# A change to a kernel

A Trainium2 kernel in Tile for eight cores. Each change is traced through the code before it is run; then its result is given, and at the end why.

## The reference

~~~python
import numpy as np
import jax
import jax.numpy as jnp
def _softmax(x, axis=-1):
    return jax.nn.softmax(x, axis=axis)
def _gelu(x):
    return jax.nn.gelu(x, approximate=True)
def _silu(x):
    return jax.nn.silu(x)
def _sigmoid(x):
    return jax.nn.sigmoid(x)
def _layernorm(x, axis=-1, eps=1e-05):
    m = jnp.mean(x, axis=axis, keepdims=True)
    v = jnp.var(x, axis=axis, keepdims=True)
    return (x - m) / jnp.sqrt(v + eps)
def _scatter_add(tgt, idx, src, axis=0):
    return tgt.at[idx].add(src)
def _segment_sum(src, seg, n):
    return jax.ops.segment_sum(src, seg, n)
kernel_name = 'mk_xattn_ffn_d1_seqx_r4_040e11'
def setup_float32(seed: int=0):
    np.random.seed(seed)
    _w = jnp.asarray
    def _rec_inputs():
        import jax
        import jax.numpy as jnp
        _rk = jax.random.key(0)
        x = -0.0002928 + 1 * jax.random.normal(jax.random.fold_in(_rk, 1), (128, 128, 256), jnp.float32)
        _lenS = 128 - jax.random.randint(jax.random.fold_in(_rk, 7), (128,), 0, max(1, 128 // 4) + 1, jnp.int32)
        _lenS2 = 128 - jax.random.randint(jax.random.fold_in(_rk, 8), (128,), 0, max(1, 128 // 4) + 1, jnp.int32)
        _ctx_1024P = jax.random.normal(jax.random.fold_in(_rk, 11), (128, 16, 256), jnp.float32)
        _ctx_1024c = jax.random.dirichlet(jax.random.fold_in(_rk, 511), 0.3 * jnp.ones((16,), jnp.float32), (128, 128))
        _ctx_1024t = jnp.einsum('bsk,bkd->bsd', _ctx_1024c, _ctx_1024P)
        _ctx_1024t = _ctx_1024t * jax.lax.rsqrt(jnp.mean(jnp.square(_ctx_1024t)) + 1e-12) * 0.953939
        ctx_1024 = 4.13588e-05 + 0.999923 * (_ctx_1024t + 0.3 * jax.random.normal(jax.random.fold_in(_rk, 611), (128, 128, 256), jnp.float32))
        return (x, ctx_1024)
    x, ctx_1024 = _rec_inputs()
    def _L0_xattn_setup():
        import jax, jax.numpy as jnp
        import numpy as np
        HIDDEN = 256
        NUM_HEADS = 16
        HEAD_DIM = HIDDEN // NUM_HEADS
        SCALE = 1.0 / float(np.sqrt(HEAD_DIM))
        key = jax.random.key(0)
        ks = jax.random.split(key, 10)
        B, SQ, SKV = (2, 512, 1024)
        init = 0.02
        return {'query_states': jax.random.normal(ks[0], (B, SQ, HIDDEN), dtype=jnp.float32), 'key_value_states': jax.random.normal(ks[1], (B, SKV, HIDDEN), dtype=jnp.float32), 'Wq': jax.random.normal(ks[2], (HIDDEN, HIDDEN), dtype=jnp.float32) * init, 'bq': jnp.zeros((HIDDEN,), dtype=jnp.float32), 'Wk': jax.random.normal(ks[3], (HIDDEN, HIDDEN), dtype=jnp.float32) * init, 'bk': jnp.zeros((HIDDEN,), dtype=jnp.float32), 'Wv': jax.random.normal(ks[4], (HIDDEN, HIDDEN), dtype=jnp.float32) * init, 'bv': jnp.zeros((HIDDEN,), dtype=jnp.float32), 'Wo': jax.random.normal(ks[5], (HIDDEN, HIDDEN), dtype=jnp.float32) * init, 'bo': jnp.zeros((HIDDEN,), dtype=jnp.float32)}
    _L0_xattn_all = _L0_xattn_setup()
    _L0_xattn_in = {k: v for k, v in _L0_xattn_all.items() if k in ('Wq', 'bq', 'Wk', 'bk', 'Wv', 'bv', 'Wo', 'bo')}
    del _L0_xattn_all
    def _L0_ffn_setup():
        import jax, jax.numpy as jnp
        import numpy as np
        B, K, D = (128, 32, 256)
        E = 32
        H = int(D * 0.25)
        def _rsqrt_uniform(key, shape, d):
            bound = d ** (-0.5)
            return jax.random.uniform(key, shape, jnp.float32, -bound, bound)
        key = jax.random.key(0)
        ks = jax.random.split(key, 7)
        return {'x': jax.random.normal(ks[0], (B, K, D), jnp.float32), 'router_w': _rsqrt_uniform(ks[1], (E, D), D), 'router_b': _rsqrt_uniform(ks[2], (E,), D), 'weights1': _rsqrt_uniform(ks[3], (E, D, H), H), 'bias1': _rsqrt_uniform(ks[4], (E, H), H), 'weights2': _rsqrt_uniform(ks[5], (E, H, D), D), 'bias2': _rsqrt_uniform(ks[6], (E, D), D)}
    _L0_ffn_all = _L0_ffn_setup()
    _L0_ffn_in = {k: v for k, v in _L0_ffn_all.items() if k in ('router_w', 'router_b', 'weights1', 'bias1', 'weights2', 'bias2')}
    del _L0_ffn_all
    return {'x': x, 'ctx_1024': ctx_1024, 'L0_xattn_Wq': _L0_xattn_in['Wq'], 'L0_xattn_bq': _L0_xattn_in['bq'], 'L0_xattn_Wk': _L0_xattn_in['Wk'], 'L0_xattn_bk': _L0_xattn_in['bk'], 'L0_xattn_Wv': _L0_xattn_in['Wv'], 'L0_xattn_bv': _L0_xattn_in['bv'], 'L0_xattn_Wo': _L0_xattn_in['Wo'], 'L0_xattn_bo': _L0_xattn_in['bo'], 'L0_ffn_router_w': _L0_ffn_in['router_w'], 'L0_ffn_router_b': _L0_ffn_in['router_b'], 'L0_ffn_weights1': _L0_ffn_in['weights1'], 'L0_ffn_bias1': _L0_ffn_in['bias1'], 'L0_ffn_weights2': _L0_ffn_in['weights2'], 'L0_ffn_bias2': _L0_ffn_in['bias2']}
def reference_float32(x, ctx_1024, L0_xattn_Wq, L0_xattn_bq, L0_xattn_Wk, L0_xattn_bk, L0_xattn_Wv, L0_xattn_bv, L0_xattn_Wo, L0_xattn_bo, L0_ffn_router_w, L0_ffn_router_b, L0_ffn_weights1, L0_ffn_bias1, L0_ffn_weights2, L0_ffn_bias2):
    import jax
    import jax.numpy as jnp
    def _L0_xattn_ref(query_states, key_value_states, Wq, bq, Wk, bk, Wv, bv, Wo, bo):
        import jax, jax.numpy as jnp
        import numpy as np
        HIDDEN = 256
        NUM_HEADS = 16
        HEAD_DIM = HIDDEN // NUM_HEADS
        SCALE = 1.0 / float(np.sqrt(HEAD_DIM))
        B, SQ, _ = query_states.shape
        _, SKV, _ = key_value_states.shape
        q = query_states @ Wq.T + bq
        k = key_value_states @ Wk.T + bk
        v = key_value_states @ Wv.T + bv
        q = q.reshape(B, SQ, NUM_HEADS, HEAD_DIM).transpose(0, 2, 1, 3) * SCALE
        k = k.reshape(B, SKV, NUM_HEADS, HEAD_DIM).transpose(0, 2, 1, 3)
        v = v.reshape(B, SKV, NUM_HEADS, HEAD_DIM).transpose(0, 2, 1, 3)
        scores = jnp.einsum('bhqd,bhkd->bhqk', q, k)
        attn = jax.nn.softmax(scores, axis=-1)
        ctx = jnp.einsum('bhqk,bhkd->bhqd', attn, v)
        ctx = ctx.transpose(0, 2, 1, 3).reshape(B, SQ, HIDDEN)
        return ctx @ Wo.T + bo
    def _L0_ffn_ref(x, router_w, router_b, weights1, bias1, weights2, bias2):
        import jax, jax.numpy as jnp
        import numpy as np
        B, K, D = (128, 32, 256)
        E = 32
        H = int(D * 0.25)
        def _rsqrt_uniform(key, shape, d):
            bound = d ** (-0.5)
            return jax.random.uniform(key, shape, jnp.float32, -bound, bound)
        b, k, d = x.shape
        x_flat = x.reshape(-1, d)
        n = x_flat.shape[0]
        logits = x_flat @ router_w.T + router_b
        routed_idx = jnp.argmax(logits, axis=-1)
        def expert_mlp(w1, b1, w2, b2):
            h = jax.nn.relu(x_flat @ w1 + b1)
            return jax.nn.relu(h @ w2 + b2)
        y_all = jax.vmap(expert_mlp)(weights1, bias1, weights2, bias2)
        out_flat = y_all[routed_idx, jnp.arange(n)]
        return out_flat.reshape(b, k, d)
    x = x + _L0_xattn_ref(_layernorm(x, axis=-1), ctx_1024, L0_xattn_Wq, L0_xattn_bq, L0_xattn_Wk, L0_xattn_bk, L0_xattn_Wv, L0_xattn_bv, L0_xattn_Wo, L0_xattn_bo)
    x = x + _L0_ffn_ref(_layernorm(x, axis=-1), L0_ffn_router_w, L0_ffn_router_b, L0_ffn_weights1, L0_ffn_bias1, L0_ffn_weights2, L0_ffn_bias2)
    return x
_drawn_inputs = setup_float32
def setup_float32(seed=0):
    import zlib
    import numpy as np
    out = dict(_drawn_inputs(seed))
    spreads = {'L0_xattn_bq': (0.0, 0.8),
     'L0_xattn_bk': (0.0, 0.8),
     'L0_xattn_bv': (0.0, 0.1),
     'L0_xattn_bo': (0.0, 0.1)}
    factors = {'L0_xattn_Wq': 6.776, 'L0_xattn_Wk': 6.384, 'L0_ffn_bias1': 5.772}
    for name, (base, spread) in spreads.items():
        noise = np.random.default_rng([zlib.crc32(name.encode()), seed]).standard_normal(out[name].shape)
        drawn = base * np.exp(spread * noise) if base else spread * noise
        out[name] = jnp.asarray(drawn.astype(out[name].dtype))
    for name, factor in factors.items():
        out[name] = (out[name] * factor).astype(out[name].dtype)
    return out
def setup_inputs():
    return {k: jnp.asarray(v).astype(jnp.bfloat16) for k, v in setup_float32(0).items()}
def reference(**inputs):
    out = reference_float32(**{k: v.astype(jnp.float32) for k, v in inputs.items()})
    return jax.tree.map(lambda v: v.astype(jnp.bfloat16), out)
~~~

## The kernel

This version passes the check below. Parts that the changes do not touch are left out, as marked.

~~~python
import contextlib
import numpy as np
import ml_dtypes
import concourse.bass as bass
import concourse.tile as tile
from concourse import mybir
from concourse.libnrt import PhysicalAddress
from concourse.replica_groups import get_dma_mask_from_physical, logical_to_physical_core_id
BF = mybir.dt.bfloat16
F32 = mybir.dt.float32
I32 = mybir.dt.int32
AF = mybir.ActivationFunctionType
ALU = mybir.AluOpType
AX = mybir.AxisListType
P = 128
T = 16
D = 256
E = 32
G = 4
PHASES = ((0, 8, 128), (8, 16, 128))
XROWS = 8192
ALLC = ("core_a", "core_b", "hbm")
def input_shard_spec():
    return {"x": (ALLC, None, None), "ctx_1024": (ALLC, None, None)}
def _np_bf(a):
    return np.ascontiguousarray(np.asarray(a, dtype=np.float32).astype(ml_dtypes.bfloat16))
def kernel(tc, ins, outs):
# ... lines 28 to 44 left out
    ebase_d = nc.inline_tensor(np.tile(eb[None], (P, 1, 1)).astype(np.float32), name="c_ebase")
    with (
        tc.sbuf_pool(name="const", bufs=1) as ap,
        tc.sbuf_pool(name="wk", bufs=2) as wk,
        contextlib.ExitStack() as px_,
    ):
# ... lines 51 to 53 left out
        xs = [nc.dram_tensor("xs_scratch%d" % k, (XROWS, D), BF) for k in range(2)]
        ys = [nc.dram_tensor("ys_scratch%d" % k, (XROWS, D), BF) for k in range(2)]
        ident = ap.tile([P, P], BF, name="ident")
        tri = ap.tile([P, P], BF, name="tri")
        ones = ap.tile([P, P], BF, name="ones")
        selt = ap.tile([P, P], BF, name="selt")
        selt64 = ap.tile([P, P], BF, name="selt64")
        mask = ap.tile([P, 2], F32, name="mask")
        ebase = ap.tile([P, 2, E], F32, name="ebase")
        w1 = ap.tile([P, E, 2, 64], BF, name="w1")
        w2 = ap.tile([P, 16, D], BF, name="w2")
        b2p = ap.tile([P, 16, D], BF, name="b2p")
        b1t = ap.tile([P, 16], F32, name="b1t")
        b1b = ap.tile([P, 16], BF, name="b1b")
        x2 = ap.tile([P, T, D], BF, name="x2")
        destf = ap.tile([P, T], F32, name="destf")
        desti = ap.tile([P, T], I32, name="desti")
        land = [ap.tile([P, 7, 2 * D], BF, name="land%d" % g) for g in range(8)]
        x_sb = ap.tile([P, T, D], BF, name="x_sb")
        c_sb = ap.tile([P, T, D], BF, name="c_sb")
        zt = ap.tile([P, 4 * D], BF, name="zt")
        nc.sync.dma_start(ident[:], ident_d[:, :])
        wsb = {}
        for n in ("Wq", "Wk", "Wv", "Wo"):
            wsb[n] = ap.tile([P, 2, D], BF, name="w_" + n)
        def ldw(eng, n):
            eng.dma_start(wsb[n][:], ins["L0_xattn_" + n][:, :].rearrange("(k p) d -> p k d", p=P))
        def ldx(g, n=G):
            s = slice(g * G, g * G + n)
            nc.sync.dma_start(x_sb[:, s, :], x[s, :, :].rearrange("b p d -> p b d"))
        def ldc(g, n=G):
            s = slice(g * G, g * G + n)
            nc.scalar.dma_start(c_sb[:, s, :], ctx[s, :, :].rearrange("b p d -> p b d"))
        ldx(0)
        ldc(0)
        ldw(nc.sync, "Wq")
        ldw(nc.scalar, "Wk")
        ldw(nc.scalar, "Wv")
        rw_sb = ap.tile([E, D], BF, name="rw_sb")
        nc.scalar.dma_start(rw_sb[:], ins["L0_ffn_router_w"][:, :])
        cols = {}
        cbt = ap.tile([P, 4, 2], BF, name="cbt")
        cft = ap.tile([P, 4, 2], F32, name="cft")
        for k, n in enumerate(("bq", "bk", "bv", "bo")):
            nc.gpsimd.dma_start(cbt[:, k, :], ins["L0_xattn_" + n][:].rearrange("(k p) -> p k", p=P))
            cols[n] = cft[:, k, :]
        nc.gpsimd.dma_start(mask[:], mask_d[:, :])
        ldw(nc.sync, "Wo")
        bo_bc = ap.tile([P, D], BF, name="bo_bc")
        nc.sync.dma_start(bo_bc[:], ins["L0_xattn_bo"][:].partition_broadcast(P))
        ldx(1)
        ldc(1)
# ... lines 106 to 109 left out
        rb_bc = ap.tile([P, E], BF, name="rb_bc")
        nc.sync.dma_start(rb_bc[:], ins["L0_ffn_router_b"][:].partition_broadcast(P))
        nc.gpsimd.dma_start(tri[:], tri_d[:, :])
        nc.gpsimd.dma_start(ebase[:], ebase_d[:, :, :])
        mh = ap.tile([P, T], F32, name="mh")
        nc.vector.memset(mh[:], -0.5)
        warm = ap.tile([P, 1], F32, name="warm")
# ... lines 117 to 119 left out
        V = ap.tile([P, T, 16, 17], BF, name="V")
        nc.vector.memset(V[:, :, :, 16:17], 1.0)
        R = ap.tile([P, T + 2, E], BF, name="R")
        nc.vector.memset(R[:], 0.0)
        def late_loads():
            for k, n in ((0, 8), (1, 8)):
                nc.sync.dma_start(
                    xs[k][0 : n * 512, :].rearrange("(q p f) d -> p q (f d)", p=P, f=4),
                    zt[:].unsqueeze(1).to_broadcast([P, n, 4 * D]),
                )
            nc.sync.dma_start(w1[:], ins["L0_ffn_weights1"][:, :, :].rearrange("e (p k) h -> p e k h", k=2))
            for q in range(2):
                nc.sync.dma_start(
                    w2[64 * q : 64 * q + 64, :, :],
                    ins["L0_ffn_weights2"][:, :, :].rearrange("(j q) h d -> q h j d", q=2)[q],
                )
                nc.sync.dma_start(
                    b2p[64 * q : 64 * q + 1, :, :],
                    ins["L0_ffn_bias2"][:, :].rearrange("(j q) d -> q j d", q=2)[q : q + 1],
                )
                nc.sync.dma_start(
                    b1b[64 * q : 64 * q + 64, :],
                    ins["L0_ffn_bias1"][:, :].rearrange("(j q) h -> q h j", q=2)[q],
                )
            nc.sync.dma_start(selt[:], sel_d[:, :])
            nc.sync.dma_start(selt64[:], sel64_d[:, :])
        wqT = ap.tile([P, 2, D], BF, name="wqT")
        wkT = ap.tile([P, 2, D], BF, name="wkT")
        wvT = ap.tile([P, 2, D], BF, name="wvT")
        woR = ap.tile([P, 2, D + E], BF, name="woR")
        rwT = ap.tile([P, 2, 2, E], BF, name="rwT")
        bop = ap.tile([P, D + E], BF, name="bop")
        bof = ap.tile([P, D + E], F32, name="bof")
        sel2 = ap.tile([P, P], BF, name="sel2")
        nc.gpsimd.memset(sel2[:], 0.0)
        nc.gpsimd.memset(sel2[0:1, :], 1.0)
        nc.gpsimd.memset(sel2[32:33, :], 1.0)
        nc.gpsimd.memset(bop[:], 0.0)
        rbf = ap.tile([P, E], F32, name="rbf")
        bqs = ap.tile([P, 2], F32, name="bqs")
        Z = ap.tile([P, T, E], F32, name="Z")
        mv1 = ap.tile([P, T, 2], F32, name="mv1")
        mv2 = ap.tile([P, T, 2], F32, name="mv2")
        rs1 = ap.tile([P, T], F32, name="rs1")
        sd1 = ap.tile([P, T], F32, name="sd1")
        nm1 = ap.tile([P, T], F32, name="nm1")
        rs2 = ap.tile([P, T], F32, name="rs2")
        sd2 = ap.tile([P, T], F32, name="sd2")
        nm2 = ap.tile([P, T], F32, name="nm2")
        M = ap.tile([P, T, E], BF, name="M")
        recs = ap.tile([P, T, 16], F32, name="recs")
        badi = ap.tile([P, 1], I32, name="badi")
        def mm(shape, dt):
            return psM.tile(shape, dt, name="mm")
        gb = [dict() for _ in range(4)]
        def ln1_stats(t):
            st = wk.tile([P, 6], F32, name="st")
            nc.vector.bn_stats(st[:], x_sb[:, t, :])
            nc.vector.bn_aggr(mv1[:, t, :], st[:])
        def ln1_a(g):
            ts = slice(g * G, g * G + G)
            ve = wk.tile([P, G], F32, name="ve1")
            nc.vector.tensor_scalar(ve[:], mv1[:, ts, 1], 1e-5, None, ALU.add)
            nc.vector.tensor_scalar(nm1[:, ts], mv1[:, ts, 0], -1.0, None, ALU.mult)
            nc.gpsimd.tensor_tensor(rs1[:, ts], ve[:], mh[:, 0:G], ALU.pow)
        def ln1_b(g):
            ts = slice(g * G, g * G + G)
            eng = nc.vector if g < 2 else nc.gpsimd
            eng.tensor_tensor(nm1[:, ts], nm1[:, ts], rs1[:, ts], ALU.mult)
            gb[g]["xn"] = wk.tile([P, G, D], BF, name="xn")
            for i in range(G):
                t = g * G + i
                eng.tensor_scalar(gb[g]["xn"][:, i, :], x_sb[:, t, :], rs1[:, t : t + 1], nm1[:, t : t + 1], ALU.mult, ALU.add)
        def ln1_c(g):
            ts = slice(g * G, g * G + G)
            nc.vector.scalar_tensor_tensor(sd1[:, ts], mv1[:, ts, 1], 1e-5, rs1[:, ts], ALU.add, ALU.mult)
        def tr(g, nm):
            src = gb[g]["xn"][:] if nm == "xnT" else c_sb[:, g * G : g * G + G, :]
            pt = mm([P, 2, G, P], BF)
            for dk in range(2):
                for i in range(G):
                    nc.tensor.transpose(pt[:, dk, i, :], src[:, i, dk * P : dk * P + P], ident[:])
            d = wk.tile([P, 2, G * P], BF, name=nm, bufs=3 if nm == "xnT" else 2)
            nc.vector.tensor_copy(d[:], pt[:].rearrange("p k a b -> p k (a b)"))
            gb[g][nm] = d
        def qk_mm(g, p):
            b = gb[g]
            if p == 0:
                b["qT"] = wk.tile([P, 2, 512], BF, name="qT")
                b["kT"] = [wk.tile([P, 2, 512], BF, name="kT%d" % q) for q in range(2)]
            pk = mm([P, 512], F32)
            for dk in range(2):
                nc.tensor.matmul(pk[:], wkT[:, dk, p * P : p * P + P], b["cT"][:, dk, :], start=dk == 0, stop=dk == 1)
            pq = mm([P, 512], F32)
            for dk in range(2):
                nc.tensor.matmul(pq[:], wqT[:, dk, p * P : p * P + P], b["xnT"][:, dk, :], start=dk == 0, stop=dk == 1)
            b["pk"], b["pq"] = pk, pq
        def qk_act(g, p):
            b = gb[g]
            kk = wk.tile([P, 512], BF, name="kk")
            nc.scalar.activation(kk[:], b["pk"][:], AF.Identity, bias=cols["bk"][:, p : p + 1])
            nc.scalar.activation(b["qT"][:, p, :], b["pq"][:], AF.Identity, bias=bqs[:, p : p + 1])
            b["kk"] = kk
        def qk_dve(g, p):
            b = gb[g]
            for q in range(2):
                nc.vector.tensor_scalar(b["kT"][q][:, p, :], b["kk"][:], mask[:, q : q + 1], None, ALU.mult)
        def vz_mm(g, a0):
            b = gb[g]
            pv = mm([P, 2, D], F32)
            for a in range(2):
                i = a0 * 2 + a
                for dk in range(2):
                    nc.tensor.matmul(pv[:, a, :], b["cT"][:, dk, i * P : i * P + P], wvT[:, dk, :], start=dk == 0, stop=dk == 1)
            b["pv%d" % a0] = pv
        def vz_act(g, a0):
            t = g * G + a0 * 2
            nc.scalar.copy(V[:, t : t + 2, :, 0:16], gb[g]["pv%d" % a0][:].rearrange("p a (h e) -> p a h e", e=16))
        PTs = {}
        def scores(t, rr):
# ... lines 240 to 242 left out
            if rr == 0:
                PTs[t] = wk.tile([P, 4, 512], BF, name="PT", bufs=3)
            ps = psS.tile([P, 2, 512], F32, name="S")
# ... lines 246 to 258 left out
        def av_mm(t):
            PT = PTs.pop(t)
            av = avt[t][0]
            for r in range(4):
                for pp in range(2):
                    for q in range(2):
                        h = 8 * pp + 2 * r + q
                        c0 = (pp * 2 + q) * P
                        nc.tensor.matmul(av[:, h, :], PT[:, r, c0 : c0 + P], V[:, t, h, :], start=True, stop=True)
        def av_dve(t):
            av = avt[t][0]
            rec = recs[:, t, :]
            nc.vector.reciprocal(rec, av[:, :, 16])
            att = wk.tile([P, 16, 16], BF, name="att")
            nc.vector.tensor_tensor(att[:], av[:, :, 0:16], rec.unsqueeze(2).to_broadcast([P, 16, 16]), ALU.mult)
            atts[t] = att
        aTs = {}
        def o1_mm(t, pt):
            af = atts.pop(t)[:].rearrange("p a b -> p (a b)")
            for dk in range(2):
                nc.tensor.transpose(pt[:, dk, :], af[:, dk * P : dk * P + P], ident[:])
        def o1_dve(t, pt):
            aT = wk.tile([P, 2, P], BF, name="aT")
            nc.vector.tensor_copy(aT[:], pt)
            aTs[t] = aT
        def a_tile(ta, to):
            bank = psA.tile([P, 512], F32, name="av")
            if ta is not None:
                avt[ta] = (bank[:, 0:272].rearrange("p (h e) -> p h e", e=17),)
            return bank[:, 384:512].bitcast(BF).rearrange("p (k c) -> p k c", c=P)
        pos = {}
        def by_pe(t):
            return True
        def pre(g):
            for i in range(G):
                t = g * G + i
                if not by_pe(t):
                    xp = wk.tile([P, D], F32, name="xp", bufs=4)
                    nc.gpsimd.tensor_tensor(xp[:], x_sb[:, t, :], bof[:, 0:D], ALU.add)
                    gb[g][i] = xp
        def o2_mm(t):
# ... lines 300 to 303 left out
            if pe:
                nc.tensor.matmul(po[:, 0 : D + E], sel2[:], bop[:], start=True, stop=False)
                nc.tensor.matmul(po[:, 0:D], ident[:], x_sb[:, t, :], start=False, stop=False)
                for dk in range(2):
                    nc.tensor.matmul(po[:, 0 : D + E], aT[:, dk, :], woR[:, dk, :], start=False, stop=dk == 1)
            else:
                for dk in range(2):
                    nc.tensor.matmul(po[:, 0:D], aT[:, dk, :], woR[:, dk, 0:D], start=dk == 0, stop=dk == 1)
                nc.tensor.matmul(po[:, D : D + E], sel2[:], bop[:, D:], start=True, stop=False)
                for dk in range(2):
                    nc.tensor.matmul(po[:, D : D + E], aT[:, dk, :], woR[:, dk, D:], start=False, stop=dk == 1)
            for dk in range(2):
                for hl in range(2):
                    nc.tensor.matmul(po[:, 288:320], gb[g]["xnT"][:, dk, i * P : i * P + P], rwT[:, dk, hl, :], start=dk + hl == 0, stop=dk + hl == 2)
            pos[t] = po
        def o2_act(t):
            if by_pe(t):
                nc.scalar.copy(x2[:, t, :], pos[t][:, 0:D])
        def o2_dve(t):
            po = pos[t]
            g, i = divmod(t, G)
            if not by_pe(t):
                nc.vector.tensor_tensor(x2[:, t, :], po[:, 0:D], gb[g].pop(i)[:], ALU.add)
            zt_ = wk.tile([P, E], F32, name="zt_")
            nc.vector.tensor_copy(zt_[:], po[:, D : D + E])
            nc.vector.scalar_tensor_tensor(Z[:, t, :], po[:, 288:320], sd1[:, t : t + 1], zt_[:], ALU.mult, ALU.add)
            st2 = wk.tile([P, 6], F32, name="st2")
            nc.vector.bn_stats(st2[:], x2[:, t, :])
            nc.vector.bn_aggr(mv2[:, t, :], st2[:])
        def phase_of(g):
            for k, (a, b_, c) in enumerate(PHASES):
                if a <= g * G < b_:
                    return k
        def r1x(g):
            for i in range(G):
                t = g * G + i
                eng = nc.vector if g == 3 and i % 2 else nc.gpsimd
                eng.tensor_scalar(gb[g]["xn2"][:, i, :], x2[:, t, :], rs2[:, t : t + 1], nm2[:, t : t + 1], ALU.mult, ALU.add)
        def r1a(g):
            ts = slice(g * G, g * G + G)
            ve = wk.tile([P, G], F32, name="ve2")
            nc.vector.tensor_scalar(ve[:], mv2[:, ts, 1], 1e-5, None, ALU.add)
            nc.vector.tensor_scalar(nm2[:, ts], mv2[:, ts, 0], -1.0, None, ALU.mult)
            nc.gpsimd.tensor_tensor(rs2[:, ts], ve[:], mh[:, 0:G], ALU.pow)
            nc.gpsimd.tensor_tensor(nm2[:, ts], nm2[:, ts], rs2[:, ts], ALU.mult)
            gb[g]["xn2"] = wk.tile([P, G, D], BF, name="xn2")
            if g < 3:
                r1x(g)
        def r1b(g):
            ts = slice(g * G, g * G + G)
            val = wk.tile([P, G, E], F32, name="val")
            nc.vector.tensor_tensor(val[:], Z[:, ts, :], rs2[:, ts].unsqueeze(2).to_broadcast([P, G, E]), ALU.mult)
            nc.vector.tensor_tensor(val[:], val[:], rbf[:].unsqueeze(1).to_broadcast([P, G, E]), ALU.add)
            mx = wk.tile([P, G], F32, name="mx")
            nc.vector.tensor_reduce(mx[:], val[:], AX.X, ALU.max)
            nc.vector.tensor_tensor(M[:, ts, :], val[:], mx[:].unsqueeze(2).to_broadcast([P, G, E]), ALU.is_ge)
        def r2a(g):
            ts = slice(g * G, g * G + G)
            k = phase_of(g)
            first = g * G == PHASES[k][0]
            prt = pos[g * G + 6] if g < 3 else psX.tile([P, 512], F32, name="px")
            prk = prt[:, 320 : 320 + G * E].rearrange("p (a b) -> p a b", b=E)
            nc.tensor.matmul(prk, tri[:], M[:, ts, :], start=True, stop=False)
            for d in range(1, G):
                nc.tensor.matmul(prk[:, d:, :], ones[:], M[:, g * G : g * G + G - d, :], start=False, stop=first and d == G - 1)
            prev = range(PHASES[k][0] // G, g)
            for g0 in prev:
                nc.tensor.matmul(prk, ones[:], R[:, g0, :].unsqueeze(1).to_broadcast([P, G, E]), start=False, stop=g0 == prev[-1])
            gb[g]["prk"] = prk
        def r2d(g):
            ts = slice(g * G, g * G + G)
            k = phase_of(g)
            prk = gb[g]["prk"]
            rk = wk.tile([P, G, E], F32, name="rk")
            nc.vector.tensor_tensor(rk[:], prk, ebase[:, 0, :].unsqueeze(1).to_broadcast([P, G, E]), ALU.add)
            nc.vector.tensor_tensor(rk[:], rk[:], M[:, ts, :], ALU.mult)
            nc.vector.tensor_reduce(destf[:, ts], rk[:], AX.X, ALU.add)
            nc.vector.tensor_scalar(desti[:, ts], destf[:, ts], 0.0, float(XROWS - 1), ALU.max, ALU.min)
        def r2b(g, lo=0, hi=G):
            b = gb[g]
            k = phase_of(g)
            for i in range(lo, hi):
                t = g * G + i
                sc = nc.gpsimd.indirect_dma_start(
                    out=xs[k][:, :], out_offset=bass.IndirectOffsetOnAxis(ap=desti[:, t : t + 1], axis=0),
                    in_=b["xn2"][:, i, :], in_offset=None,
                )
                tc.declare_no_dep(sc.ins, group="scat%d" % k, reason="rows are disjoint")
                tc.add_to_no_dep_group("scat%d" % k, sc.ins)
        def r2c(g):
            ts = slice(g * G, g * G + G)
            with nc.allow_low_precision("counts up to 4 are exact"):
                nc.vector.tensor_reduce(R[:, g, :], M[:, ts, :].rearrange("p t e -> p e t"), AX.X, ALU.add)
        mo = {}
        def m_load(k, ch):
            rows = slice(ch * 512, ch * 512 + 512)
            xe = (c_sb if ch < 4 else x_sb)[:, 4 * (ch % 4) : 4 * (ch % 4) + 4, :]
            nc.sync.dma_start(xe, xs[k][rows, :].rearrange("(e s) d -> s e d", s=P))
            mo[k, ch] = [xe, rows]
        def m_tr(k, ch, evac=nc.vector.tensor_copy):
            xe = mo[k, ch][0]
            px = psX.tile([P, 4, 2, P], BF, name="px")
            xr = xe.rearrange("p e (d k) -> p e k d", k=2)
            for e in range(4):
                for kk in range(2):
                    nc.tensor.transpose(px[:, e, kk, :], xr[:, e, kk, :], ident[:])
            xT = wk.tile([P, 4, 2, P], BF, name="xT")
            evac(xT[:], px[:])
            mo[k, ch][0] = xT
        def m_g1(k, ch):
            xT = mo[k, ch][0]
            ph = psH.tile([P, 2, P], F32, name="ph")
            hs = wk.tile([P, 2, P], BF, name="hs", bufs=3)
            for jj in range(2):
                for q in range(2):
                    for kk in range(2):
                        nc.tensor.matmul(
                            ph[64 * q : 64 * q + 64, jj, :], w1[:, ch * 4 + 2 * jj + q, kk, :], xT[:, 2 * q + jj, kk, :],
                            start=kk == 0, stop=kk == 1, tile_position=(0, 64 * q),
                        )
            for jj in range(2):
                j = ch * 2 + jj
                nc.scalar.activation(hs[:, jj, :], ph[:, jj, :], AF.Relu, bias=b1t[:, j : j + 1])
            mo[k, ch][0] = hs
        def m_g2(k, ch):
            hs, rows = mo.pop((k, ch))
            if k == 1:
                yt = (c_sb if ch < 4 else x_sb)[:, 4 * (ch % 4) : 4 * (ch % 4) + 4, :]
            else:
                yt = wk.tile([P, 4, D], BF, name="yt", bufs=4)[:] if ch > 3 else V[:].rearrange("p t h e -> p (t h e)")[:, ch * 1024 : ch * 1024 + 1024].rearrange("p (a b) -> p a b", b=D)
            py = [psY.tile([P, 2, D], F32, name="py") for _ in range(2)]
            for jj in range(2):
                j = ch * 2 + jj
                for st_ in range(2):
                    for q in range(2):
                        rs = slice(64 * q, 64 * q + 64)
                        lh = hs[rs, jj, :] if st_ == 0 else selt[rs, :]
                        rh = w2 if st_ == 0 else b2p
                        nc.tensor.matmul(py[q][:, jj, :], lh, rh[rs, j, :], start=st_ == 0, stop=st_ == 1, tile_position=(64 * q, 0))
            nc.scalar.activation(yt[:, 0:2, :], py[0][:], AF.Relu)
            nc.vector.tensor_scalar(yt[:, 2:4, :], py[1][:], 0.0, None, ALU.max)
            yts.append((nc.gpsimd, ys[k][rows, :].rearrange("(e s) d -> s e d", s=P), yt))
        yts = []
        def m_st():
            while yts:
                eng, d, y = yts.pop(0)
                eng.dma_start(d, y)
        vf = V[:].rearrange("p t h e -> p (t h e)")
        def gather(t):
            nc.gpsimd.indirect_dma_start(
                out=vf[:, t * D : t * D + D], out_offset=None, in_=ys[phase_of(t // G)][:, :],
                in_offset=bass.IndirectOffsetOnAxis(ap=desti[:, t : t + 1], axis=0),
            )
        def gadd(t):
            nc.vector.tensor_tensor(x2[:, t, :], vf[:, t * D : t * D + D], x2[:, t, :], ALU.add)
        def guard_a():
            rmx = wk.tile([P, 2], F32, name="rmx", bufs=1)
            nc.vector.tensor_reduce(rmx[:, 0:1], recs[:].rearrange("p t h -> p (t h)"), AX.X, ALU.max)
            nc.vector.tensor_reduce(rmx[:, 1:2], recs[:].rearrange("p t h -> p (t h)"), AX.X, ALU.min)
            f1 = wk.tile([P, 1], F32, name="f1", bufs=1)
            nc.vector.tensor_scalar(f1[:], rmx[:, 0:1], 1e25, None, ALU.is_gt)
            fb = wk.tile([P, 1], BF, name="fb", bufs=1)
            nc.vector.scalar_tensor_tensor(fb[:], rmx[:, 1:2], 1e-25, f1[:], ALU.is_lt, ALU.add)
            pc = psY.tile([P, 512], F32, name="py")
            nc.tensor.matmul(pc[:, 0:1], ones[:], fb[:], start=True, stop=True)
            for k in range(2):
                gs = range(PHASES[k][0] // G, PHASES[k][1] // G)
                for g in gs:
                    nc.tensor.matmul(pc[:, 32 + 32 * k : 64 + 32 * k], ones[:], R[:, g, :], start=g == gs[0], stop=g == gs[-1])
            cs = wk.tile([P, 4], F32, name="cs", bufs=1)
            for k in range(2):
                nc.vector.tensor_reduce(cs[:, k : k + 1], pc[:, 32 + 32 * k : 64 + 32 * k], AX.X, ALU.max)
            nc.vector.tensor_reduce(cs[:, 2:3], pc[:, 32:96], AX.X, ALU.add)
            b = wk.tile([P, 3], F32, name="bb", bufs=1)
            nc.vector.tensor_scalar(b[:, 0:1], cs[:, 0:1], float(PHASES[0][2]), None, ALU.is_gt)
            nc.vector.scalar_tensor_tensor(b[:, 1:2], cs[:, 1:2], float(PHASES[1][2]), b[:, 0:1], ALU.is_gt, ALU.add)
            nc.vector.scalar_tensor_tensor(b[:, 2:3], cs[:, 2:3], float(T * P), b[:, 1:2], ALU.not_equal, ALU.add)
            nc.vector.tensor_tensor(badi[:], b[:, 2:3], pc[:, 0:1], ALU.add)
        def guard_b():
            bad = nc.values_load(badi[0:1, 0:1], min_val=0, max_val=1024, skip_runtime_bounds_check_because="a sum of 131 flags")
            with tc.If(bad > 0):
                slow()
        def slow():
            for k in range(2):
                nc.sync.dma_start(ys[k][XROWS - 1 : XROWS, :], zt[0:1, 0:D])
            nc.vector.memset(desti[:], XROWS - 1)
            vf = V[:].rearrange("p t h e -> p (t h e)")
            carved = {}
            at = [0]
            big3 = wk.tile([P, 4, 512], BF, name="PT", bufs=3)[:].rearrange("p a b -> p (a b)")
            places = {
                "sm": big3[:, 0:1024].bitcast(F32), "pr": big3[:, 1024:1536], "PT": big3[:, 1536:2048],
                "H": wk.tile([P, 4, 512], BF, name="PT", bufs=3)[:].rearrange("p a b -> p (a b)"),
                "selB": wk.tile([P, 4, 512], BF, name="PT", bufs=3)[0:E].rearrange("p a b -> p (a b)"),
            }
            def w(shape, dt, n):
                if n not in carved:
                    size = int(np.prod(shape[1:]))
                    if n in places:
                        fl = places[n][:, 0:size]
                    elif size >= 200:
                        fl = vf[0 : shape[0], at[0] : at[0] + size]
                        at[0] += size
                    else:
                        return wk.tile(shape, dt, name="sl_" + n, bufs=1)
                    if len(shape) == 3:
                        fl = fl.rearrange("p (a b) -> p a b", b=shape[2])
                    elif len(shape) == 4:
                        fl = fl.rearrange("p (a b c) -> p a b c", b=shape[2], c=shape[3])
                    carved[n] = fl
                return carved[n]
            b2t = w([E, D], BF, "b2t")
            nc.sync.dma_start(b2t[:], ins["L0_ffn_bias2"][:, :])
            def ln(src, dst, sd):
                st = w([P, 6], F32, "st")
                nc.vector.bn_stats(st[:], src)
                mv = w([P, 2], F32, "mv")
                nc.vector.bn_aggr(mv[:], st[:])
                ve = w([P, 1], F32, "ve")
                nc.vector.tensor_scalar(ve[:], mv[:, 1:2], 1e-5, None, ALU.add)
                rs = w([P, 1], F32, "rs" + sd)
                nc.gpsimd.tensor_tensor(rs[:], ve[:], mh[:, 0:1], ALU.pow)
                nm = w([P, 1], F32, "nm")
                nc.vector.scalar_tensor_tensor(nm[:], mv[:, 0:1], -1.0, rs[:], ALU.mult, ALU.mult)
                nc.vector.tensor_scalar(dst, src, rs[:], nm[:], ALU.mult, ALU.add)
                sdt = w([P, 1], F32, "sd" + sd)
                nc.vector.tensor_tensor(sdt[:], ve[:], rs[:], ALU.mult)
                return rs, sdt
            def bank():
                return psY.tile([P, 512], F32, name="py")
            def tposed(srcs, n):
                px = psX.tile([P, 4, 2, P], BF, name="px")
                for k, s in enumerate(srcs):
                    nc.tensor.transpose(px[:, 0, k, :], s, ident[:])
                d = w([P, 2, P], BF, n)
                nc.vector.tensor_copy(d[:], px[:, 0, :, :])
                return d
            selB = w([E, E, 64], BF, "selB")
            nc.vector.tensor_copy(selB[:], ident[0:E, 0:E].unsqueeze(2).to_broadcast([E, E, 64]))
            with tc.For_i(0, T, 1) as t:
                xt = w([P, D], BF, "x")
                ct = w([P, D], BF, "c")
                nc.sync.dma_start(xt[:].unsqueeze(1), x[bass.ds(t, 1), :, :].rearrange("b p d -> p b d"))
                nc.sync.dma_start(ct[:].unsqueeze(1), ctx[bass.ds(t, 1), :, :].rearrange("b p d -> p b d"))
                xn = w([P, D], BF, "xn")
                _, sda = ln(xt[:], xn[:], "1")
                xnT = tposed([xn[:, 0:P], xn[:, P:D]], "xnT")
                cT = tposed([ct[:, 0:P], ct[:, P:D]], "cT")
                kk = w([P, 2, P], BF, "kk")
                qT = w([P, 2, P], BF, "qT")
                for p in range(2):
                    pk = bank()
                    for dk in range(2):
                        nc.tensor.matmul(pk[:, 0:P], wkT[:, dk, p * P : p * P + P], cT[:, dk, :], start=dk == 0, stop=dk == 1)
                    nc.scalar.activation(kk[:, p, :], pk[:, 0:P], AF.Identity, bias=cols["bk"][:, p : p + 1])
                    pq = bank()
                    for dk in range(2):
                        nc.tensor.matmul(pq[:, 0:P], wqT[:, dk, p * P : p * P + P], xnT[:, dk, :], start=dk == 0, stop=dk == 1)
                    nc.scalar.activation(qT[:, p, :], pq[:, 0:P], AF.Identity, bias=bqs[:, p : p + 1])
                kT = w([P, 2, 2, P], BF, "kT")
                for q in range(2):
                    nc.vector.tensor_scalar(kT[:, q, :, :], kk[:], mask[:, q : q + 1], None, ALU.mult)
                pv = bank()
                for dk in range(2):
                    nc.tensor.matmul(pv[:, 0:D], cT[:, dk, :], wvT[:, dk, :], start=dk == 0, stop=dk == 1)
                Vs = w([P, 16, 17], BF, "V")
                nc.vector.memset(Vs[:, :, 16:17], 1.0)
                nc.scalar.copy(Vs[:, :, 0:16], pv[:, 0:D].rearrange("p (h e) -> p h e", e=16))
                att = w([P, 16, 16], BF, "att")
                for r in range(4):
# ... lines 574 to 586 left out
                    px = psX.tile([P, 4, 2, P], BF, name="px")
                    for c in range(4):
                        nc.tensor.transpose(px[:, c, 0, :], pr[:, c, :], ident[:])
                    PT = w([P, 4, P], BF, "PT")
# ... lines 591 to 601 left out
                po = bank()
                nc.tensor.matmul(po[:, 0 : D + E], sel2[:], bop[:], start=True, stop=False)
                nc.tensor.matmul(po[:, 0:D], ident[:], xt[:], start=False, stop=False)
                for dk in range(2):
                    nc.tensor.matmul(po[:, 0 : D + E], aT[:, dk, :], woR[:, dk, :], start=False, stop=dk == 1)
                for dk in range(2):
                    for hl in range(2):
# ... lines 609 to 625 left out
                px = psX.tile([P, 4, 2, P], BF, name="px")
# ... lines 627 to 631 left out
                H = w([P, 16, P], BF, "H")
# ... lines 633 to 651 left out
                for j in range(16):
                    nc.tensor.matmul(py[:, 0:D], H[:, j, :], w2[:, j, :], start=j == 0, stop=False)
                nc.tensor.matmul(py[:, 0:D], ohT[:], b2t[:], start=False, stop=True)
                nc.vector.scalar_tensor_tensor(x2[:, bass.ds(t, 1), :], py[:, 0:D].unsqueeze(1), 0.0, xm[:].unsqueeze(1), ALU.max, ALU.add)
        def store0(g):
            nc.scalar.dma_start(
                out[g * G : g * G + G, :, :].rearrange("b p d -> p b d"), x2[:, g * G : g * G + G, :]
            )
        with tc.collective(replica_groups=[list(range(8))], shared_outs=[l[:] for l in land], sems=8) as cc:
            def send(g):
                for arm in tc.SwitchCoreId([mybir.EngineType.Pool, mybir.EngineType.SP], n=128):
                    r = arm.logical % 8
                    if r == 0:
                        if g == 0:
                            cc.wait_entry_barrier(synchronizes=[l[:] for l in land])
                        nc.sync.dma_start(
                            out[g * 2 : g * 2 + 2, :, :].rearrange("b p d -> p b d"), x2[:, g * 2 : g * 2 + 2, :]
                        )
                        cc.wait_inc(cc.sems[g], _expected(arm), acquire=[land[g][:]])
                        for b in range(2):
                            nc.sync.dma_start(
                                out[:, :, :].rearrange("(r t) p d -> t p r d", r=8)[g * 2 + b, :, 1:8, :],
                                land[g][:, :, b * D : b * D + D],
                            )
                    else:
                        pa, mk = _target(arm)
                        cc.remote_dma(
                            land[g][:, r - 1, :], x2[:, g * 2 : g * 2 + 2, :].rearrange("p b d -> p (b d)"),
                            remote_sem=cc.sems[g], pid=pa.pnc, routing_id=pa.rid, dma_engine_mask=mk,
                        )
# ... lines 682 to 686 left out
            def wtr(n, dst, sc):
                pt = mm([P, 2, D], BF)
                for dk in range(2):
                    for ok in range(2):
                        nc.tensor.transpose(pt[:, dk, ok * P : ok * P + P], wsb[n][:, ok, dk * P : dk * P + P], ident[:])
                nc.scalar.activation(dst, pt[:], AF.Copy, scale=sc)
# ... lines 693 to 708 left out
            qk_dve(0, 1)
            nc.gpsimd.memset(b2p[:], 0.0)
            ln1_b(1)
            def prep_o():
                wtr("Wo", woR[:, :, 0:D], 1.0)
                rsum = ap.tile([E, 1], F32, name="rsum")
                nc.vector.tensor_reduce(rsum[:], rw_sb[:], AX.X, ALU.add)
                nc.vector.tensor_scalar(rsum[:], rsum[:], 1.0 / D, None, ALU.mult)
                rwc = ap.tile([E, D], F32, name="rwc")
                nc.vector.tensor_scalar(rwc[:], rw_sb[:], rsum[:], None, ALU.subtract)
                rwh = ap.tile([E, 2, D], BF, name="rwh")
# ... lines 720 to 727 left out
            def prep_o2():
# ... lines 729 to 734 left out
                bvb = ap.tile([P, 2, P], BF, name="bvb")
                bob = ap.tile([P, 2, P], BF, name="bob")
# ... lines 737 to 742 left out
                for k in range(2):
                    nc.tensor.matmul(pb[:, D : D + E], bvb[:, k, :], woR[:, k, D : D + E], start=k == 0, stop=False)
                for k in range(2):
                    for hl in range(2):
                        nc.tensor.matmul(pb[:, D : D + E], bob[:, k, :], rwT[:, k, hl, :], start=False, stop=k + hl == 2)
                nc.vector.tensor_tensor(bof[:, 0:D], pb[:, 0:D], bo_bc[:], ALU.add)
                nc.vector.tensor_copy(bof[:, D : D + E], pb[:, D : D + E])
                nc.vector.tensor_copy(bop[0:1, :], bof[0:1, :])
                bl = ap.tile([P, D + E], BF, name="bl")
                nc.vector.tensor_copy(bl[32:33, :], bof[32:33, :])
                nc.vector.tensor_tensor(bop[32:33, :], bof[32:33, :], bl[32:33, :], ALU.subtract)
            NS = T + 16
            FP = {t: [] for t in range(-1, NS)}
            FA = {t: [] for t in range(-1, NS)}
            FD = {t: [] for t in range(-1, NS)}
            FQ = {t: [] for t in range(-1, NS)}
            FE = {t: [] for t in range(-1, NS)}
# ... lines 760 to 775 left out
            for i in range(4):
                FD[i // 2].append(lambda i=i: ln1_stats(8 + i))
                FD[2 + i].append(lambda i=i: ln1_stats(12 + i))
            FD[1].append(lambda: ln1_a(2))
            FQ[2].append(lambda: ln1_b(2))
            FD[5].append(lambda: ln1_a(3))
            FQ[6].append(lambda: ln1_b(3))
            FP[1].append(prep_o)
            FP[2].insert(0, prep_o2)
            FQ[1].append(lambda: pre(0))
            FD[1].append(late_loads)
            FD[8].append(lambda: nc.vector.tensor_copy(b1t[:], b1b[:]))
            F0 = {t: [] for t in range(NS)}
            for c in range(7):
                FQ[14].append(lambda c=c: m_load(0, c))
            FQ[T + 3].append(lambda: m_load(0, 7))
            for g in range(4):
                b = g * G + 7
                FD[b].insert(0, lambda g=g: r1a(g))
                if g < 3:
                    FD[b + 1].insert(0, lambda g=g: r1b(g))
                    FP[b + 2].insert(0, lambda g=g: r2a(g))
                    FD[b + 2] += [lambda g=g: r2d(g), lambda g=g: r2c(g)]
                    FQ[b + 2].append(lambda g=g: r2b(g, 0, 2 if g == 2 else G))
            for t in range(T + 4):
                for f in F0[t]:
                    f()
                for f in FA[t]:
                    f()
                if t < T:
                    scores(t, 0)
                ta = t - 1 if 1 <= t <= T else None
                to = t - 2 if 2 <= t <= T + 1 else None
                if ta is not None or to is not None:
                    pt = a_tile(ta, to)
                if ta is not None:
                    av_mm(ta)
                if to is not None:
                    o1_mm(to, pt)
                if t < T:
                    scores(t, 1)
                if ta is not None:
                    av_dve(ta)
                if to is not None:
                    o1_dve(to, pt)
                if 4 <= t <= T + 3:
                    o2_dve(t - 4)
                if 3 <= t <= T + 2:
                    o2_mm(t - 3)
                    o2_act(t - 3)
                for f in FP[t]:
                    f()
                for f in FD[t]:
                    f()
                for f in FE[t]:
                    f()
                for f in FQ[t]:
                    f()
            px_.close()
            psX = px_.enter_context(tc.psum_pool(name="psX", bufs=2))
            psH = px_.enter_context(tc.psum_pool(name="psH", bufs=2))
            psY = px_.enter_context(tc.psum_pool(name="psY", bufs=4))
            def it(k, c):
                if c < 8:
                    m_tr(k, c)
                if 1 <= c <= 8:
                    m_g1(k, c - 1)
                if 3 <= c <= 10:
                    m_g2(k, c - 3)
                    if k == 0:
                        m_st()
            m_tr(0, 0, nc.scalar.copy)
            m_tr(0, 1, nc.scalar.copy)
            m_g1(0, 0)
            m_tr(0, 2, nc.scalar.copy)
            r1x(3)
            r2b(2, 2)
            r1b(3)
            m_g1(0, 1)
            m_tr(0, 3, nc.scalar.copy)
            m_g2(0, 0)
            r2a(3)
            m_g1(0, 2)
            r2d(3)
            r2c(3)
            r2b(3)
            m_g2(0, 1)
            m_st()
            m_tr(0, 4)
            m_g1(0, 3)
            m_load(1, 0)
            m_load(1, 1)
            guard_a()
            for c in range(5, 11):
                it(0, c)
                if c < 8:
                    m_load(1, 2 * c - 8)
                    m_load(1, 2 * c - 7)
            guard_b()
            for t in range(6):
                gather(t)
            for c in range(11):
                it(1, c)
                if c == 3:
                    gadd(0)
                    gadd(1)
                    send(0)
                    gather(6)
                    gather(7)
                if c == 5:
                    gadd(2)
                    gadd(3)
                    send(1)
                if c == 6:
                    gadd(4)
                    gadd(5)
                    send(2)
                if c == 7:
                    gadd(6)
                    gadd(7)
                    send(3)
                if c >= 6:
                    m_st()
            for t in range(8, T):
                gather(t)
                if t % 2 and t > 9:
                    gadd(t - 3)
                    gadd(t - 2)
                    send((t - 3) // 2)
            gadd(14)
            gadd(15)
            send(7)
            ctx_m.__exit__(None, None, None)
def _phys(arm, rank):
    base = arm.logical - arm.logical % 8
    return logical_to_physical_core_id(base + rank, arm.node_id_4, trn_type="TRN2")
def _target(arm):
    ph = _phys(arm, 0)
    return PhysicalAddress.from_phys(ph, node_id=arm.node_id_4), get_dma_mask_from_physical(arm.pa.phys, ph)
def _expected(arm):
    me = arm.pa.phys
    return sum(bin(get_dma_mask_from_physical(_phys(arm, rr), me)).count("1") for rr in range(1, 8))
~~~

## The check

Each version is built for the chip and then run in the instruction-level simulator with its race detector on. The run must end, and the outputs must be finite and agree with the reference within bounds. A version can fail by a data race, a semaphore race, a deadlock, NaN or inf, wrong values, a read of memory that it has not written, or a refusal by the build. The simulator fills memory that was never written with NaN and refuses most reads of bytes that still belong to an earlier tile. Tile gives a tile its slot at its first write; tiles of one tag take their slots in the order in which the code first writes them, while other ready work may be reordered; a deadlock over slots is found when the kernel is built.

## Change 1, to the kernel above

~~~diff
--- before.py
+++ after.py
@@ -442,7 +442,7 @@
                         nc.tensor.matmul(py[q][:, jj, :], lh, rh[rs, j, :], start=st_ == 0, stop=st_ == 1, tile_position=(64 * q, 0))
             nc.scalar.activation(yt[:, 0:2, :], py[0][:], AF.Relu)
             nc.vector.tensor_scalar(yt[:, 2:4, :], py[1][:], 0.0, None, ALU.max)
-            yts.append((nc.gpsimd, ys[k][rows, :].rearrange("(e s) d -> s e d", s=P), yt))
+            yts.append((nc.sync, ys[k][rows, :].rearrange("(e s) d -> s e d", s=P), yt))
         yts = []
         def m_st():
             while yts:
@@ -481,7 +481,7 @@
             nc.vector.tensor_tensor(badi[:], b[:, 2:3], pc[:, 0:1], ALU.add)
         def guard_b():
             bad = nc.values_load(badi[0:1, 0:1], min_val=0, max_val=1024, skip_runtime_bounds_check_because="a sum of 131 flags")
-            with tc.If(bad > 0):
+            with tc.If(bad > 0, preferred_fallthrough_block=False):
                 slow()
         def slow():
             for k in range(2):
@@ -863,39 +863,43 @@
             m_st()
             m_tr(0, 4)
             m_g1(0, 3)
-            m_load(1, 0)
-            m_load(1, 1)
             guard_a()
-            for c in range(5, 11):
+            for c in range(5, 7):
                 it(0, c)
-                if c < 8:
-                    m_load(1, 2 * c - 8)
-                    m_load(1, 2 * c - 7)
+                m_load(1, c - 5)
             guard_b()
+            for c in range(7, 11):
+                it(0, c)
+                if c < 9:
+                    m_load(1, c - 5)
+            for c in range(4, 8):
+                m_load(1, c)
             for t in range(6):
                 gather(t)
             for c in range(11):
                 it(1, c)
-                if c == 3:
+                if c == 4:
                     gadd(0)
                     gadd(1)
+                if c == 5:
+                    gadd(2)
+                    gadd(3)
+                if c == 6:
+                    gadd(4)
+                    gadd(5)
+                if c == 6:
+                    m_st()
                     send(0)
                     gather(6)
                     gather(7)
-                if c == 5:
-                    gadd(2)
-                    gadd(3)
-                    send(1)
-                if c == 6:
-                    gadd(4)
-                    gadd(5)
-                    send(2)
-                if c == 7:
+                if c == 8:
+                    m_st()
                     gadd(6)
                     gadd(7)
-                    send(3)
-                if c >= 6:
-                    m_st()
+            m_st()
+            send(1)
+            send(2)
+            send(3)
             for t in range(8, T):
                 gather(t)
                 if t % 2 and t > 9:
~~~

### Trace

1. Hunks in diff order.
 - `m_g2`: the queue entry for `ys[k][rows, :]` stores changes from `nc.gpsimd` to `nc.sync`. It touches DRAM `ys[0]`, `ys[1]` and source views in V, tag "yt", c_sb and x_sb.
 - `guard_b`: `tc.If(bad > 0, preferred_fallthrough_block=False)`, a new keyword on the branch around `slow()`.
 - Phase-0 tail: `m_load(1, ·)` is spread out and moved later. `guard_b()` moves from after `it(0,10)` to between `it(0,6)` and `it(0,7)`.
 - Phase-1 loop: gadds 0 to 5 go to c = 4, 5, 6. `m_st`, `send(0)` and gathers 6, 7 go to c == 6. `m_st` and gadds 6, 7 go to c == 8. A final `m_st` and `send(1..3)` follow the loop.

2. Store engine. `eng.dma_start(d, y)` now issues from SP. Source and destination are both BF, so there is no cast, accumulate or indirection that would require the Pool queue. The Trainium skill's DMA page assigns plain copies to SP or ACT. The source `yt` is `[P, 4, D]` with partitions in dim 0, and the destination is `s e d` of 512 rows, so shapes agree. Each row is 512 bytes, so one transfer has 128·4 runs over 16 engines, far below 65,535 descriptors. The operand is legal.

3. Order of these stores against the gathers. Stores leave on SP, while gathers leave on Pool with `in_=ys[phase_of(t // G)][:, :]`. Could a gather see an older `ys`? Queue order would not protect it even on one queue: the skill's DMA page says two DMAs on one engine are unordered without the completion semaphore. The order comes from Tile's tracking of the `ys` accesses. The neighbouring `xs[k]` path works that way already: zero fill on SP, scatter on Pool, `m_load` on SP. The gather names the whole of `ys`, so it overlaps every traced store. What remains is that each store must be traced before the gather that needs it.

4. Trace order for `ys[0]`. `it(0, c)` calls `m_g2(0, c-3)` then `m_st()`. Before the loops, `m_g2(0,0)`, `m_g2(0,1)` and an `m_st` occur. Then c=5 gives chunk 2, c=6 chunk 3, c=7 chunk 4, and c=10 chunk 7. The loops 5..6 and 7..10 cover them all. `gather(0..5)` follows, and gathers 6, 7 come later still. Every phase-0 store precedes every phase-0 gather.

5. Trace order for `ys[1]`. `it(1,c)` does `m_g2(1,c-3)` with no `m_st` of its own. At c == 6 the list holds chunks 0..3 and drains. At c == 8 it holds 4, 5. After c = 10 it holds 6, 7, and the new `m_st()` after the loop drains those. `for t in range(8, T): gather(t)` begins afterwards. Holding stores back ties up no slot, because `yt` there is a slice of c_sb or x_sb.

6. `m_load(1, ch)` coverage. c=5 gives 0, c=6 gives 1, c=7 gives 2, c=8 gives 3 (guard `c < 9`), then `range(4, 8)` gives 4..7. Each chunk is loaded once, and all before `it(1,0)` whose `m_tr(1,0)` reads `mo[1,0]`. The key `(1, ch)` does not collide with a live `(0, ch)`.

7. Does a load overwrite phase-0 data? `m_load(1, ch)` reuses the region of `m_load(0, ch)`, last read by `m_tr(0, ch)`. Chunks 0..3 are transposed before the loops, chunk 4 just before `guard_a`, chunks 5, 6, 7 at c = 5, 6, 7. Loads 4..7 come after c = 10. Each write is later in the trace than its last reader. The source, `xs[1]`, is scattered by `r2b(2)`, `r2b(2, 2)` and `r2b(3)`, all earlier.

8. `guard_b` moved ahead: is `badi` written? `guard_a()` ends with a full write `nc.vector.tensor_tensor(badi[:], ...)` and runs before `it(0,5)`. It precedes the `values_load`.

9. What does `slow()` overwrite while phase 0 is unfinished? It carves V through `vf`, writes `desti`, x2, and row 8191 of both `ys`.
 - V: phase-0 `yt` uses V only for ch 0..3 (`if ch > 3 else V`). Chunk 3 is stored at c=6, before the guard. Chunks 4..7 use tag "yt". No V staging occurs after the branch until the gathers, so nothing is clobbered.
 - `desti`: the last scatters using it are `r2b(3)`, earlier. The gathers come after and are meant to use 8191.
 - Row 8191: the later stores cover rows up to 7·512+511 = 4095, so the zero row survives.
 - x2: only gadds and sends touch it afterwards.

10. Slots live across the branch. After `it(0,6)` the pending tiles are `hs` of chunks 4 and 5 (bufs=3) and `xT` of chunk 6 (bufs=2). PSUM tiles px, ph and py have all been evacuated. `slow()` asks for px, py, three PT (bufs=3, all old PT popped) and `sl_` tags of its own. The printed lines take no xT, hs or yt. Parts of `slow` are left out, but its shown helpers `bank`, `tposed` and `w` give those tags only. After the branch yt takes exactly four tiles for four buffers. No slot cycle appears.

11. The keyword `preferred_fallthrough_block`. It affects which side of the branch falls through. No condition or body changes, and `bad > 0` still selects `slow()`. Whether the builder takes the name is not shown by the printed code; the Trainium skill does not say. This stays a residual risk rather than a finding.

12. SP blocking on the root. In `send(0)` the arm r == 0 runs `cc.wait_inc(cc.sems[g], ...)`. Could new SP stores behind it starve the thing it waits for? Increments of `sems[0]` come from the seven other cores' `cc.remote_dma`, which need their own x2 after gadd(0), gadd(1). These need gathers from their own `ys[0]`, stored on their own SP before the switch. Other arms contain no `cc.wait_inc` in the printed send. On the root, the stores of chunks 4..7 wait behind `send(0)` and then proceed, and `send(4)` onward comes after them everywhere. All cores run sends 0..7 in the same order. The wait graph has no cycle.

13. Sends against gadds. `send(0)` needs tiles 0, 1 (c=4). `send(1)` needs 2, 3 (c=5), `send(2)` 4, 5 (c=6), `send(3)` 6, 7 (gathered at c=6, added at c=8). The sends 1..3 follow the loop. t = 11, 13, 15 still give sends 4, 5, 6, and `send(7)` closes. Each group g is sent once, so `_expected` is met once per semaphore.

14. Gather destination. `gather(t)` writes `vf[:, t*256 : ...]`, over the V staging of chunk t//4. Those stores are now SP DMAs reading V, traced earlier, so the write-after-read edge is on record for a later Pool DMA. It does not depend on the engine.

15. SP order around loads. `m_load(1,0)` on SP waits for Pool scatters of phase 1. These depend on DVE's `desti`, `xn2` and the zero fill traced in `late_loads`, none of which waits for a phase-0 `ys` store. An SP queue holding a store behind that load only loses time.

16. Weighing. The riskiest new access is the early `slow()` over V and `desti` with phase 0 unfinished; it closes on `yt ... if ch > 3` and on `r2b(3)` being earlier. The store-to-gather pair across SP and Pool closes on trace order with the whole-`ys` gather. What remains is the unseen keyword. The forecast is a pass.

Verdict before the run: it passes the check (chance of passing: 85 in 100).

### Result

The version passed the check.

## Why change 1 passed

A near version gave wrong values:

~~~text
AssertionError: relative error 6.196088e-02 > 2e-2
assert 0.06196088402495849 < 0.02
~~~

From that version to this one:

~~~diff
--- before.py
+++ after.py
@@ -443,5 +443,5 @@
             nc.scalar.activation(yt[:, 0:2, :], py[0][:], AF.Relu)
             nc.vector.tensor_scalar(yt[:, 2:4, :], py[1][:], 0.0, None, ALU.max)
-            yts.append((nc.gpsimd if k == 0 else nc.sync, ys[k][rows, :].rearrange("(e s) d -> s e d", s=P), yt))
+            yts.append((nc.sync, ys[k][rows, :].rearrange("(e s) d -> s e d", s=P), yt))
         yts = []
         def m_st():
@@ -864,13 +864,13 @@
             m_tr(0, 4)
             m_g1(0, 3)
-            m_load(1, 0)
-            m_load(1, 1)
             guard_a()
-            for c in range(5, 11):
+            for c in range(5, 7):
                 it(0, c)
-                if c == 5:
-                    m_load(1, 2)
-                    m_load(1, 3)
+                m_load(1, c - 5)
             guard_b()
+            for c in range(7, 11):
+                it(0, c)
+                if c < 9:
+                    m_load(1, c - 5)
             for c in range(4, 8):
                 m_load(1, c)
@@ -888,12 +888,13 @@
                     gadd(4)
                     gadd(5)
-                if c == 7:
-                    gadd(6)
-                    gadd(7)
-                if c == 7:
+                if c == 6:
                     m_st()
                     send(0)
                     gather(6)
                     gather(7)
+                if c == 8:
+                    m_st()
+                    gadd(6)
+                    gadd(7)
             m_st()
             send(1)
~~~

The place that could most easily break is the order of `gather(6)`, `gather(7)` against `gadd(6)`, `gadd(7)`. `gather(t)` fills `vf[:, t * D : t * D + D]` with the expert outputs, and `gadd(t)` adds that same slice into `x2`. Tile orders these accesses as the code writes them, so an add written first reads whatever V held before. Here the gathers stand under `if c == 6` and the adds under `if c == 8`.

The near version had both under c == 7, with the adds in the first block and the gathers in the second. At that point columns 1536 to 2047 of `vf` hold old phase-0 staging from chunk 1. That data was written and is finite, so no race, NaN or unwritten read appears. By that order tiles 6 and 7 of 16 took wrong addends, which fits a relative error of 6.196088e-02 with no other complaint; the message names no tile. Of the other differing lines, phase-0 stores on `nc.gpsimd`, the loads of chunks 0 to 3 and `guard_b()` after the loop do not explain it: all stand that way in the original kernel, which passes. The original kernel gathered them at c == 3 and added them at c == 7.

The rule comes from the code: `gadd` must follow its `gather` in program order.

On a chip. No chip run of this version is shown, and a pass in the simulator leaves that open.

The trace in hindsight. The forecast was right. Step 13 decided it with "gathered at c=6, added at c=8", though step 16 ranked the early `slow()` as riskiest instead. Step 12 is loose in one premise: `cc.wait_inc` only declares the count and holds no engine. The SP DMAs that read `land[g]` are what wait for it, so the later SP stores do queue behind them and the step's conclusion stands. Recounts agree: stores of chunks 0..3 at c == 6, 4 and 5 at c == 8, 6 and 7 after the loop; sends 4, 5, 6 from t = 11, 13, 15. The result settles step 11's doubt for the build: the keyword is accepted. Step 10 rested partly on left-out lines of `slow`. The printed result does not show that the `slow()` branch was taken, so step 9 stays an argument from code.

To carry over. When gathers and the adds that consume them are moved between loop trips, check for each tile that its gather is written before its add, since an already written buffer reused through the same tile, as V is here, gives finite stale data and no race.
